# A change to a kernel

A Trainium2 kernel in raw Bass. Each change is traced through the code before it is run; then its result is given, and at the end why.

## The inputs

From the reference program:

~~~python
kernel_name = 'mk_conv_preact_d2_conv_nhwc256_f69d02'
~~~

The reference program's inputs, by name, type and shape:

~~~text
x: float32 [8, 64, 64, 256]
L0_conv_dw_w: float32 [3, 3, 1, 256]
L0_conv_dw_b: float32 [256]
L0_conv_om_w: float32 [256, 864]
L0_conv_om_b: float32 [864]
L0_conv_vp_w: float32 [256, 256]
L0_conv_vp_b: float32 [256]
L0_conv_op_w: float32 [256, 256]
L1_conv_kernel: float32 [3, 3, 256, 256]
L1_conv_bias: float32 [256]
~~~

## The kernel

This version passes the check below. Parts that the changes do not touch are left out, as marked.

~~~python
from contextlib import ExitStack
import concourse.bass as bass
import numpy as np
from concourse import mybir
F32 = mybir.dt.float32
BF16 = mybir.dt.bfloat16
ALU = mybir.AluOpType
ACT = mybir.ActivationFunctionType
AX_X = mybir.AxisListType.X
P = 128
H = W = 64
HW = H * W
C = 256
CH = C // P
G, GC = 32, 8
TAPS = 9
Q = P // G
QR = H // Q
SR = 4
STEPS = QR // SR
TOK = SR * W
WR = SR + 4
VR, VW = QR + 4, W + 4
D5 = 5
# ... lines 25 to 30 stand in the diff
GROUP = C // 32
KROWS, CB = 3 * 32, P // 32
FARTHEST = H - 1
EPS = 1e-5
def at_least(eng, sem, value):
    if not isinstance(value, int) or value > 0:
        eng.wait_ge(sem, value)
def bg_before(n, j):
    return n * BG_IMG + (0 if j == 0 else j * (DW_UNITS + V_UNITS) + V_UNITS)
def row_groups(j):
    return [0, 1] if j == 0 else [j + 1]
def shares(count, part, parts):
    return range(count * part // parts, count * (part + 1) // parts)
def layer0_stats(nc, x, consts, tables, NI):
    with ExitStack() as ctx:
        sb = lambda name, shape, dt=F32: ctx.enter_context(nc.sbuf_tensor(name, shape, dt))
        sem = lambda name: ctx.enter_context(nc.semaphore(name))
        xt = sb("st_x", [P, CH, HW])
        bs = sb("st_bs", [P, CH, HW // 512, 6])
        bs_all = sb("st_bs_all", [P, NI, CH * HW // 512 * 6])
        mv = sb("st_mv", [P, NI, CH, 2])
# ... lines 52 to 54 left out
        with nc.Block() as block:
            @block.sync
            def _(sp):
                def image(n):
                    for h in range(CH):
                        at_least(sp, half_summed[h], n)
# ... lines 61 to 66 left out
            def _(dve):
                def image(n):
                    for h in range(CH):
                        dve.wait_ge(x_loaded[h], (n + 1) * 16)
                        if h == 0:
                            at_least(dve, kept, n)
# ... lines 73 to 90 left out
def group_tables(nc, mv, consts, tables, NI, u):
    NS = NI * CH
    with ExitStack() as ctx:
        sb = lambda name, shape, dt=F32: ctx.enter_context(nc.sbuf_tensor(name, shape, dt))
        sem = lambda name: ctx.enter_context(nc.semaphore(name))
# ... lines 96 to 99 left out
        with nc.Block() as block:
            @block.vector
            def _(dve):
                dve_steps = [0]
                def after(ins):
                    dve_steps[0] += 1
                    ins.then_inc(v, 1)
# ... lines 107 to 114 left out
                after(nc.vector.tensor_tensor(var[:, :], flat[:, :, 1], mean[:, :], ALU.add))
                dve.wait_ge(pe_done, 2)
                after(nc.vector.tensor_scalar(var[:, :], ps[:, 1, 0:NS], EPS, None, ALU.add))
# ... lines 118 to 133 left out
def tap_rects(ky, kx):
    if ky == 0 and kx == 0:
        return [(0, 3, 0, 3)], []
    if ky == 0:
        return [(0, 3, 2, 3)], [(0, 3, 0, 2)]
    if kx == 0:
        return [(2, 3, 0, 3)], [(0, 2, 0, 3)]
    return [(2, 3, 2, 3)], [(0, 2, 0, 3), (2, 3, 0, 2)]
def layer0(nc, x, zeros, w_dram, x2, consts, tables, mv2, reach, NI):
    with ExitStack() as ctx:
        sb = lambda name, shape, dt=F32: ctx.enter_context(nc.sbuf_tensor(name, shape, dt))
        psum = lambda name, shape: ctx.enter_context(nc.psum_tensor(name, shape, F32))
        sem = lambda name: ctx.enter_context(nc.semaphore(name))
        win = sb("win", [P, CH, Q, WR, W])
        xdw = sb("xdw", [P, CH, Q, TOK])
        val = sb("val", [P, GC, VR, VW])
        hat = sb("hat", [P, 2, 2, 3, TOK])
        msk = sb("msk", [P, 2, TOK])
        over = sb("over", [P, 2, TOK], BF16)
        over_sum = sb("over_sum", [P, 2, TAPS])
        over_max = sb("over_max", [P, 1])
# ... lines 155 to 174 stand in the diff
        vpb = sb("vpb", [P, GC])
        mv_now = sb("mv_now", [P, CH, 2])
        gn = sb("gn", [P, 2, 2, CH])
        bs2 = sb("bs2", [P, CH, STEPS * 2, 6])
        ps_xy = psum("ps_xy", [P, 2, 2, TOK])
        ps_m = psum("ps_m", [P, 2, TOK])
        ps_bg = psum("ps_bg", [P, 2, 512])
        ps_add = psum("ps_add", [P, 3 * 2, TOK])
        weights_loaded, diag_made, val_zero = sem("weights_loaded"), sem("diag_made"), sem("val_zero")
        win_loaded, win_normed = sem("win_loaded"), sem("win_normed")
        tri_loaded, tri_normed, gn_spread = sem("tri_loaded"), sem("tri_normed"), sem("gn_spread")
        bg_full, bg_free = sem("bg_full"), sem("bg_free")
        om_full, om_free, msk_free = sem("om_full"), sem("om_free"), sem("msk_free")
        abs_done, w0_done, hat_full = sem("abs_done"), sem("w0_done"), sem("hat_full")
        mwy_done, prod_done, wadd_done = sem("mwy_done"), sem("prod_done"), sem("wadd_done")
        pv_full, add_done, add_out = sem("pv_full"), sem("add_done"), sem("add_out")
        vadd_done = sem("vadd_done")
        acc_sent, xres_loaded = sem("acc_sent"), sem("xres_loaded")
        pj_full, pj_added, stats2 = sem("pj_full"), sem("pj_added"), sem("stats2")
        gn_kept = sem("gn_kept")
        x2_stored, over_done, aggr2 = sem("x2_stored"), sem("over_done"), sem("aggr2")
        mv_kept = sem("mv_kept")
        WL = 16 * 10
        VALUES_AT = [2, 3, 4]
        PROJECT_AT = TAPS - 4
        LATE_DW = 5
# ... lines 201 to 209 left out
        def following(n, j):
            return (n, j + 1) if j < STEPS - 1 else (n + 1, 0)
# ... lines 212 to 215 left out
        def image(v, n):
            return v[n] if isinstance(n, int) else v[bass.ds(n, 1)].rearrange("n p h r w -> p (n h) r w")
        def window_edge(q, j):
            lo = QR * q + SR * j - 2
            return max(0, -lo), WR - max(0, lo + WR - H)
        with nc.Block() as block:
            @block.sync
            def _(sp):
                for dst, name in ((dww, "dww3"), (eye3, "eye3"), (dwb, "dwb"), (omw, "omw"), (omb, "omb"), (vpw, "vpw"),
# ... lines 225 to 228 left out
                for ky in range(3):
                    for c in range(CB):
                        sp.dma_start(gn_all[32 * ky:32 * ky + 32, c, :, :], tables[32 * c:32 * c + 32, 0:2, :])\
                            .then_inc(gn_spread, 16)
                def load_window(n, j):
                    if not (isinstance(n, int) and n == 0 and j == 0):
                        n0, j0 = previous(n, j)
                        sp.wait_ge(bg_full, bg_before(n0, j0) + V_UNITS * len(row_groups(j0)))
                    for q in range(Q):
                        lo, hi = window_edge(q, j)
                        if j > 0:
                            lo = SR
                        r0 = QR * q + SR * j - 2
# ... lines 242 to 247 left out
                def load_tri(n, j, h):
                    at_least(sp, bg_full, bg_before(n, j) if h == 0 else
                             bg_before(n, j) + V_UNITS * len(row_groups(j)) + DW_UNITS // 2)
                    for ky in range(3):
                        dst = tri[32 * ky:32 * ky + 32, :, :, :, :]
                        r0 = SR * j + ky - 1
                        src = image(x_v, n)[:, h].rearrange("(c p) r w -> p c r w", p=32)
                        for q in range(Q):
                            lo, hi = max(0, -(QR * q + r0)), min(SR, H - (QR * q + r0))
# ... lines 257 to 259 left out
                    if j == 0:
                        sp.dma_start(tri[0:32, :, 0, 0, :], zero_rows).then_inc(tri_loaded, 16)
                    elif j == STEPS - 1:
                        sp.dma_start(tri[64:96, :, Q - 1, SR - 1, :], zero_rows).then_inc(tri_loaded, 16)
                def send_acc(n, j):
                    s = STEPS * n + j
                    at_least(sp, x2_stored, 16 * Q * s)
                    sp.wait_ge(vadd_done, (SHIFTS) * (s + 1))
                    sp.wait_ge(add_out, s + 1)
                    for q in range(Q):
                        for h in range(CH):
                            g0 = G * q + h * (G // CH)
                            sp.dma_start(acc_t[:, h, q * TOK:(q + 1) * TOK], acc[g0:g0 + G // CH, :, :])\
                                .then_inc(acc_sent, 16)
                    for q in range(Q):
                        r0 = QR * q + SR * j
                        sp.dma_start(xres[:, :, q, :].rearrange("p h (r w) -> p h r w", w=W),
                                     image(x_v, n)[:, :, r0:r0 + SR, :]).then_inc(xres_loaded, 16)
                def store_x2(n, j):
                    s = STEPS * n + j
                    sp.wait_ge(stats2, 4 * (s + 1))
                    for q in range(Q):
                        r0 = QR * q + SR * j
                        sp.dma_start(image(x2_v, n)[:, :, r0:r0 + SR, :],
# ... lines 284 to 290 left out
                def step(n, j, first, last):
                    if not first:
                        send_acc(*previous(n, j))
                    n2, j2 = following(*following(n, j))
                    more = not (isinstance(n, int) and n == NI - 1 and j >= STEPS - 2)
                    if more:
                        load_window(n2, j2)
                    if not last:
                        load_tri(*following(n, j), 1)
                    if more:
                        load_tri(n2, j2, 0)
                    if not first:
                        store_x2(*previous(n, j))
                steps_of_images(sp, step, None)
                send_acc(NI - 1, STEPS - 1)
                store_x2(NI - 1, STEPS - 1)
                sp.wait_ge(x2_stored, 16 * Q * STEPS * NI)
            def loads_before(n, j):
                return n * (STEPS * Q + 2) + j * Q + (1 if j > 0 else 0)
            def tri_loads_before(n, j, h):
                each = lambda j: 3 * Q + (1 if j in (0, STEPS - 1) else 0)
                return n * 2 * sum(each(i) for i in range(STEPS)) + 2 * sum(each(i) for i in range(j)) + h * each(j)
            @block.scalar
            def _(act):
                act.wait_ge(weights_loaded, WL)
# ... lines 316 to 322 stand in the diff
                        .then_inc(gn_kept, 1)
                    nc.scalar.activation(gn_tri[:, j % 2, :, :],
                                         gn_all[:, :, :, bass.ds(n * CH, CH)].rearrange("p c s n -> p (c s) n"),
                                         ACT.Copy).then_inc(gn_kept, 1)
                    act.wait_ge(gn_kept, 2 * (STEPS * n + j + 1))
                    act.wait_ge(win_loaded, 16 * (loads_before(n, j) + n_loads))
                    for h in range(CH):
                        scale, shift = gn[:, j % 2, 0, h:h + 1], gn[:, j % 2, 1, h:h + 1]
                        parts = [(0, Q, SR, WR)]
                        if j == 0:
                            parts = [(0, 1, 2, WR), (1, Q, 0, WR)]
                        elif j == STEPS - 1:
                            parts = [(0, Q - 1, SR, WR), (Q - 1, Q, SR, WR - 2)]
                        for q0, q1, r0, r1 in parts:
                            v = win[:, h, q0:q1, r0:r1, :]
                            last = nc.scalar.activation(v, v, ACT.Identity, bias=shift, scale=scale)
                    last.then_inc(win_normed, 1)
                def normalise_tri(n, j, h):
                    act.wait_ge(tri_loaded, 16 * (tri_loads_before(n, j, h) + 3 * Q + (1 if j in (0, STEPS - 1) else 0)))
                    parts = [(0, KROWS, 0, Q, 0, SR)]
                    if j == 0:
                        parts = [(0, KROWS, 0, 1, 1, SR), (32, 64, 0, 1, 0, 1), (64, KROWS, 0, 1, 0, 1),
                                 (0, KROWS, 1, Q, 0, SR)]
                    elif j == STEPS - 1:
                        parts = [(0, KROWS, 0, Q - 1, 0, SR), (0, KROWS, Q - 1, Q, 0, SR - 1),
                                 (0, 64, Q - 1, Q, SR - 1, SR)]
                    for c in range(CB):
                        for p0, p1, q0, q1, r0, r1 in parts:
                            v = tri[p0:p1, c, q0:q1, r0:r1, :]
                            last = nc.scalar.activation(v, v, ACT.Identity, bias=gn_tri[p0:p1, j % 2, 2 * c + 1, h:h + 1],
                                                        scale=gn_tri[p0:p1, j % 2, 2 * c, h:h + 1])
                    last.then_inc(tri_normed, 1)
# ... lines 355 to 360 left out
                def keep_values(n, j, part, parts):
                    s = STEPS * n + j
                    if part == 0 and (not isinstance(s, int) or s > 2):
                        act.wait_ge(vadd_done, SHIFTS * (s - 2))
                    for i in shares(V_UNITS * len(row_groups(j)), part, parts):
# ... lines 366 to 368 left out
                            for c in (2 * cp, 2 * cp + 1):
                                src = ps_bg[:, par, (c % 2) * TOK:(c % 2 + 1) * TOK].rearrange("p (r w) -> p r w", w=W)
                                parts = [(0, P, 0, SR)]
                                if g == 0:
                                    parts = [(0, G, 2, SR), (G, 2 * G, 0, SR), (2 * G, P, 0, SR)]
                                elif g == STEPS:
                                    parts = [(0, 2 * G, 0, SR), (2 * G, 3 * G, 0, SR), (3 * G, P, 0, 2)]
                                for p0, p1, r0, r1 in parts:
                                    last = nc.scalar.activation(
                                        val[p0:p1, c, SR * g + r0:SR * g + r1, 2:2 + W], src[p0:p1, r0:r1, :],
                                        ACT.Identity, bias=vpb[p0:p1, c:c + 1])
                            last.then_inc(bg_free, 1)
                def hats(n, j, k):
# ... lines 382 to 384 left out
                    at_least(act, prod_done, t - 1)
# ... lines 386 to 388 left out
                        d, b, nb = ps_xy[:, par, a, :], omb[:, 2 * k + a:2 * k + a + 1], nomb[:, 2 * k + a:2 * k + a + 1]
                        nc.scalar.activation(hat[:, par, a, 1, :], d, ACT.Abs, bias=b).then_inc(abs_done, 1)
                    for a in range(2):
                        d, b, nb = ps_xy[:, par, a, :], omb[:, 2 * k + a:2 * k + a + 1], nomb[:, 2 * k + a:2 * k + a + 1]
                        nc.scalar.activation(hat[:, par, a, 0, :], d, ACT.Relu, bias=nb, scale=-1.0)
                        last = nc.scalar.activation(hat[:, par, a, 2, :], d, ACT.Relu, bias=b)
                    last.then_inc(om_free, 1)
                    act.wait_ge(abs_done, 1 + 2 * (t + 1))
                    if k == 0:
                        at_least(act, over_done, STEPS * n + j - 1)
                    nc.scalar.activation(over[:, :, :], hat[:, par, :, 1, :], ACT.Relu, bias=consts["minus1"][:, 0:1],
                                         accum_out=over_sum[:, j % 2, k:k + 1]).then_inc(w0_done, 1)
                    act.wait_ge(w0_done, t + 1)
                    nc.scalar.activation(hat[:, par, :, 1, :], hat[:, par, :, 1, :], ACT.Copy, bias=1.0,
                                         scale=-1.0).then_inc(hat_full, 1)
                def summed(n, j):
                    s = STEPS * n + j
                    act.wait_ge(add_done, SHIFTS * (s + 1))
                    at_least(act, acc_sent, 16 * CH * Q * s)
                    nc.scalar.activation(acc[:, 0:C_PE, :], ps_add[:, 0:C_PE, :], ACT.Copy).then_inc(add_out, 1)
                normalise(0, 0)
# ... lines 410 to 436 stand in the diff
            def _(pe):
                pe.wait_ge(weights_loaded, WL)
                pe.wait_ge(diag_made, CH * CB * 3)
                def depthwise(n, j, u):
                    h, qp = u // 2, u % 2
                    s = STEPS * n + j
                    if qp == 0:
                        pe.wait_ge(tri_normed, CH * s + h + 1)
                    if u >= 2 or (isinstance(s, int) and s < 2):
                        pe.wait_ge(bg_free, bg_before(n, j) + V_UNITS * len(row_groups(j)) + u - 1)
                    else:
                        pe.wait_ge(pj_added, 4 * (s - 2) + u + 3)
                    for kx in (1, 0, 2):
                        o0, o1 = max(0, 1 - kx), W - max(0, kx - 1)
                        for c in range(CB):
                            out = ps_bg[32 * c:32 * c + 32, u % 2, :].rearrange("p (q r w) -> p q r w", q=2, w=W)
                            src = tri[:, c, 2 * qp:2 * qp + 2, :, o0 + kx - 1:o1 + kx - 1]
                            mm = nc.tensor.matmul(out[:, :, :, o0:o1], diag[:, h, c, kx, :], src,
                                                  start=kx == 1, stop=kx == 2)
                    mm.then_inc(bg_full, 1)
                def values(n, j, i, ci):
                    g, cp, u = row_groups(j)[i // V_UNITS], i % V_UNITS, i
                    bank, c = u % 2, 2 * cp + ci
                    r0 = 0 if g == 0 else SR
                    if u == 0 and ci == 0:
                        pe.wait_ge(win_normed, STEPS * n + j + 1)
                    if ci == 0:
                        at_least(pe, bg_free, bg_before(n, j) + u - 1)
                    for h in range(CH):
                        for q in range(Q):
                            mm = nc.tensor.matmul(ps_bg[G * q:G * q + G, bank, ci * TOK:(ci + 1) * TOK],
                                                  vpw[:, h, c, :], win[:, h, q, r0:r0 + SR, :],
# ... lines 469 to 471 left out
                def offsets(n, j, k, part=None):
                    t = (STEPS * n + j) * TAPS + k
                    par = (j + k) % 2
                    for i in range(3) if part is None else [part]:
                        if i == 0:
                            if k == 0:
                                pe.wait_ge(bg_free, bg_before(*following(n, j)))
                            at_least(pe, om_free, t - 1)
                        comp = (2 * k, 2 * k + 1, 18 + k)[i]
                        dst = (ps_xy[:, par, 0, :], ps_xy[:, par, 1, :], ps_m[:, 0, :])[i]
                        if i == 2:
                            at_least(pe, msk_free, t)
# ... lines 484 to 488 left out
                        mm.then_inc(om_full, 1)
                def project(n, j, u, tail=False):
                    s = STEPS * n + j
                    oh, tb = u // 2, u % 2
                    if u == 0:
                        pe.wait_ge(acc_sent, 16 * CH * Q * (s + 1))
                    if tail or u >= 2:
                        at_least(pe, pj_added, 4 * s + u - 1)
                    else:
                        pe.wait_ge(bg_free, bg_before(*following(*following(*following(n, j)))) - DW_UNITS + u - 1)
                    for h in range(CH):
                        mm = nc.tensor.matmul(ps_bg[:, u % 2, :], opw[:, h, P * oh:P * oh + P],
                                              acc_t[:, h, 512 * tb:512 * tb + 512], start=h == 0, stop=h == CH - 1)
                    mm.then_inc(pj_full, 1)
                def all_values(n, j, part, parts):
                    for i in shares(V_UNITS * len(row_groups(j)), part, parts):
                        for ci in range(2):
                            values(n, j, i, ci)
                def ahead(n, j, i):
                    if i < DW_UNITS:
                        depthwise(n, j, i)
# ... lines 510 to 516 stand in the diff
                        offsets(n, j, k)
                        if not last:
                            if k in VALUES_AT:
                                all_values(*following(n, j), VALUES_AT.index(k), len(VALUES_AT))
                        if not first and k >= PROJECT_AT:
                            project(*previous(n, j), k - PROJECT_AT, last)
                    if not last:
                        ahead(*following(n, j), 0)
                        ahead(*following(n, j), 1)
                    for uv in range(SHIFTS):
                        if not last and uv in AT:
                            ahead(*following(n, j), AT[uv])
                        pe.wait_ge(pv_full, SHIFTS * s + uv + 1)
                        if uv == 0:
                            at_least(pe, add_out, s)
                        for c in range(0, C_PE, 2):
                            at = slice(c, min(c + 2, C_PE))
                            mm = nc.tensor.matmul(ps_add[:, at, :], consts["ident"][:, :], pv[:, uv % PBUF, at, :],
                                                  start=uv == 0, stop=uv == SHIFTS - 1)
                        mm.then_inc(add_done, 1)
                all_values(0, 0, 0, 1)
                for i in range(AHEAD):
                    ahead(0, 0, i)
                steps_of_images(pe, step, None)
                for u in range(4):
# ... lines 542 to 547 stand in the diff
                dve.wait_ge(weights_loaded, WL)
                for h in range(CH):
                    for c in range(CB):
                        for kx in range(3):
                            nc.vector.tensor_scalar(diag[:, h, c, kx, :], eye3[:, :], dww[:, h, c, kx:kx + 1], None,
                                                    ALU.mult).then_inc(diag_made, 1)
                nc.vector.memset(over_max[:, :], 0.0).then_inc(diag_made, 1)
                dve.wait_ge(diag_made, CH * CB * 3 + 1)
                def weights(n, j, first):
                    s = STEPS * n + j
                    ws = wsum[:, :, :, :]
                    at_least(dve, pv_full, SHIFTS * s)
                    def mask_rows(k):
                        t, par = TAPS * s + k, (j + k) % 2
                        dve.wait_ge(hat_full, t + 1)
                        nc.vector.tensor_tensor(mwy[:, par, :, :], hat[:, par, 1, :, :],
                                                msk[:, par, :].unsqueeze(1).to_broadcast([P, 3, TOK]), ALU.mult)\
                            .then_inc(mwy_done, 1)
                    def product(dst, k, rect):
                        a, b, c, d = rect
                        par = (j + k) % 2
                        shape = [P, b - a, d - c, TOK]
# ... lines 570 to 575 stand in the diff
                        ky, kx = k // 3, k % 3
# ... lines 577 to 588 stand in the diff
                        if k + 1 < TAPS:
                            mask_rows(k + 1)
# ... lines 591 to 597 stand in the diff
                            residual(*previous(n, j), k - PROJECT_AT)
                    dve.wait_ge(wadd_done, (TAPS - 1) * (s + 1))
                def sample(n, j, first):
                    s = STEPS * n + j
                    dve.wait_ge(bg_free, bg_before(*following(n, j)))
                    at_least(dve, acc_sent, 16 * CH * Q * s)
                    def multiply(uv):
                        u, v = uv // D5, uv % D5
                        at_least(dve, add_done, SHIFTS * s + uv - PBUF + 1) if not isinstance(s, int) or s > 0 or uv >= PBUF else None
                        w_in = wsum[:, u, v, :].rearrange("p (r w) -> p r w", w=W).unsqueeze(1)\
                            .to_broadcast([P, GC, SR, W])
                        nc.vector.tensor_tensor(pv[:, uv % PBUF, :, :].rearrange("p c (r w) -> p c r w", w=W),
                                                val[:, 0:GC, SR * j + u:SR * j + u + SR, v:v + W], w_in, ALU.mult)\
                            .then_inc(pv_full, 1)
                    def add(uv):
                        a = acc[:, C_PE:GC, :]
                        dve.wait_ge(pv_full, SHIFTS * s + uv + 1)
                        p = pv[:, uv % PBUF, C_PE:GC, :]
                        if uv == 0:
                            ins = nc.vector.tensor_copy(a, p)
                        else:
                            dve.wait_ge(vadd_done, SHIFTS * s + uv)
                            ins = nc.vector.tensor_tensor(a, a, p, ALU.add)
                        ins.then_inc(vadd_done, 1)
                    multiply(0)
                    for uv in range(SHIFTS):
                        if uv + 1 < SHIFTS:
                            multiply(uv + 1)
                        add(uv)
                        if uv == 0:
                            if j == 1 and not (isinstance(n, int) and n == 0):
# ... lines 629 to 631 left out
                def residual(n, j, u):
# ... lines 633 to 638 left out
                    nc.vector.tensor_tensor(v, ps_bg[:, u % 2, :], v, ALU.add).then_inc(pj_added, 1)
# ... lines 640 to 673 left out
def layer0_any_offset(nc, x, w_dram, x2, consts, tables, mv2, reach, NI):
# ... lines 675 to 678 left out
    with ExitStack() as ctx:
        sb = lambda name, shape, dt=F32: ctx.enter_context(nc.sbuf_tensor(name, shape, dt))
        sem = lambda name: ctx.enter_context(nc.semaphore(name))
# ... lines 682 to 684 left out
        xdw_step = xi[:, :, 0:Q * TOK].rearrange("p h (q t) -> p h q t", q=Q)
        prj = xi[:, :, Q * TOK:2 * Q * TOK].rearrange("p h (q t) -> p h q t", q=Q)
        off = sb("g_off", [P, 3, TAPS, TOK])
        wx = sb("g_wx", [P, TAPS, TOK])
        wy = sb("g_wy", [P, TAPS, TOK])
        rows = sb("g_rows", [P, GC, SR, PADH])
        acc = sb("g_acc", [P, GC, TOK])
        tmp = sb("g_tmp", [P, GC, TOK])
        acc_t = tmp[:, :, :].rearrange("p c t -> p (c t)").rearrange("p (h t) -> p h t", h=CH)
        xres = acc[:, :, :].rearrange("p c t -> p (c t)").rearrange("p (h q t) -> p h q t", h=CH, q=Q)
        w = sb("g_w", [P, TOK])
# ... lines 696 to 703 left out
        dww = sb("g_dww", [P, CH, TAPS])
# ... lines 705 to 742 left out
        with nc.Block() as block:
            @block.sync
            def _(sp):
                with sp.If(sp.value_load(flag[0:1, 0:1], min_val=0, max_val=1) > 0):
                    for dst, name in ((dww, "dww"), (dwb, "dwb"), (omw, "omw"), (omb, "omb"), (vpw, "vpw_c"),
# ... lines 748 to 752 left out
                    for h in range(CH):
                        for y in range(0, PADH, GC * SR):
                            k = min(GC * SR, PADH - y)
                            sp.dma_start(vpad_c[:, h, y:y + k, :], zero[:, 0:k, :]).then_inc(s_zeroed, 16)
                    sp.wait_ge(s_zeroed, 16 * CH * -(-PADH // (GC * SR)))
                    with sp.Fori(0, NI) as n:
# ... lines 759 to 765 left out
                        with sp.Fori(0, STEPS) as j:
                            with sp.Fori(0, 2 * R + 1) as u:
                                take(sp, rows_used, 1)
                                for q in range(Q):
                                    sp.dma_start(rows[G * q:G * q + G, :, :, :],
                                                 vpad_g[:, :, bass.ds(j * SR + u + QR * q, SR), :]).then_inc(rows_in, 16)
                            take(sp, acc_ready, 1)
                            for q in range(Q):
                                for h in range(CH):
                                    g0 = G * q + h * (G // CH)
                                    sp.dma_start(acc_t[:, h, q * TOK:(q + 1) * TOK], acc[g0:g0 + G // CH, :, :])\
# ... lines 777 to 779 left out
                            for q in range(Q):
                                sp.dma_start(xres[:, :, q, :],
                                             of_image(x_v, n)[:, :, bass.ds(j * TOK + QR * W * q, TOK)]).then_inc(xres_in, 16)
                            take(sp, x2_ready, 1)
                            for q in range(Q):
                                sp.dma_start(of_image(x2_v, n)[:, :, bass.ds(j * TOK + QR * W * q, TOK)],
# ... lines 786 to 823 left out
            def _(pe):
                with pe.If(pe.value_load(flag[0:1, 0:1], min_val=0, max_val=1) > 0):
                    pe.wait_ge(s_weights, 16 * 7)
                    with pe.Fori(0, NI) as n:
# ... lines 828 to 836 left out
                        with pe.Fori(0, STEPS) as j:
                            for u in range(27):
                                take(pe, dw_step if u == 0 else om_read, 1)
                                for h in range(CH):
                                    for q in range(Q):
                                        mm = nc.tensor.matmul(ps[G * q:G * q + G, 1, 0:TOK], omw[:, h, u, :],
# ... lines 843 to 853 left out
            def _(dve):
                def link(ins):
                    ins.then_inc(chain, 1)
                    take(dve, chain, 1)
                with dve.If(dve.value_load(flag[0:1, 0:1], min_val=0, max_val=1) > 0):
# ... lines 859 to 862 left out
                    dve.wait_ge(s_zeroed, 16 * CH * -(-PADH // (GC * SR)))
                    nc.vector.nop().then_inc(x_free, 1)
                    with dve.Fori(0, NI) as n:
                        take(dve, x_normed_d, 1)
                        for h in range(CH):
                            dst = xdw[:, h, :].rearrange("p (r w) -> p r w", w=W)
                            for k in range(TAPS):
                                src = xpad[:, h, k // 3:k // 3 + H, k % 3:k % 3 + W]
                                if k == 0:
                                    link(nc.vector.tensor_scalar(dst, src, dww[:, h, 0:1], dwb[:, h:h + 1],
                                                                 ALU.mult, ALU.add))
                                else:
                                    link(nc.vector.scalar_tensor_tensor(out=dst, in0=src, scalar=dww[:, h, k:k + 1],
                                                                        in1=dst, op0=ALU.mult, op1=ALU.add))
                        take(dve, v_kept, 1)
                        with dve.Fori(0, STEPS) as j:
                            for h in range(CH):
                                for q in range(Q):
                                    link(nc.vector.tensor_copy(xdw_step[:, h, q, :],
                                                               xdw[:, h, bass.ds(j * TOK + QR * W * q, TOK)]))
                            nc.vector.nop().then_inc(dw_step, 1)
                            for u in range(27):
                                take(dve, om_bank, 1)
                                if u < 2 * TAPS:
                                    k, axis = u // 2, u % 2
                                    shift = float((k % 3, k // 3)[axis] - 1)
                                    link(nc.vector.tensor_scalar(off[:, axis, k, :], ps[:, 1, 0:TOK], omb[:, u:u + 1],
                                                                 shift, ALU.add, ALU.add))
                                else:
                                    link(nc.vector.tensor_scalar(off[:, 2, u - 2 * TAPS, :], ps[:, 1, 0:TOK],
                                                                 omb[:, u:u + 1], None, ALU.add))
# ... lines 894 to 897 left out
                            with dve.Fori(0, 2 * R + 1) as u:
# ... lines 899 to 903 left out
                                link(nc.vector.scalar_tensor_tensor(out=wy[:, :, :], in0=wy[:, :, :], scalar=1.0,
                                                                    in1=off[:, 2, :, :], op0=ALU.add, op1=ALU.mult))
                                link(nc.vector.tensor_scalar(at_y[:, :], at_y[:, :], 1.0, None, ALU.add))
                                link(nc.vector.memset(at_x[:, :], float(-R)))
                                take(dve, rows_in, 16 * Q)
                                with dve.Fori(0, 2 * R + 1) as v:
# ... lines 910 to 913 left out
                                    link(nc.vector.scalar_tensor_tensor(out=wx[:, :, :], in0=wx[:, :, :], scalar=1.0,
                                                                        in1=wy[:, :, :], op0=ALU.add, op1=ALU.mult))
                                    link(nc.vector.tensor_reduce(w[:, :], wx[:, :, :].rearrange("p k t -> p t k"),
                                                                 AX_X, ALU.add))
                                    link(nc.vector.tensor_tensor(
# ... lines 919 to 921 left out
                                        .to_broadcast([P, GC, SR, W]), ALU.mult))
                                    link(nc.vector.tensor_tensor(acc[:, :, :], acc[:, :, :], tmp[:, :, :], ALU.add))
                                    link(nc.vector.tensor_scalar(at_x[:, :], at_x[:, :], 1.0, None, ALU.add))
# ... lines 925 to 927 left out
                            link(nc.vector.tensor_tensor(xres, xres, prj, ALU.add))
# ... lines 929 to 938 left out
def layer1(nc, x2, w_dram, out, consts, tables, NI):
# ... lines 940 to 944 left out
    with ExitStack() as ctx:
        sb = lambda name, shape, dt=F32: ctx.enter_context(nc.sbuf_tensor(name, shape, dt))
        sem = lambda name: ctx.enter_context(nc.semaphore(name))
# ... lines 948 to 974 left out
        QUARTERS = 4
# ... lines 976 to 984 left out
        def of_image(v, n):
            return v[n] if isinstance(n, int) else v[bass.ds(n, 1)].rearrange("n p h t -> p (n h) t")
        x2_v = x2.rearrange("n (h p) t -> n p h t", p=P)
        out_v = out.rearrange("n (h p) t -> n p h t", p=P)
        def pair(n, b):
            return n // 2 if isinstance(n, int) else (n - b) // 2
        with nc.Block() as block:
            @block.sync
            def _(sp):
# ... lines 994 to 998 left out
                def image(n, b, last):
                    for i in range(QUARTERS):
                        sp.wait_ge(added, UNITS * n + UNITS // QUARTERS * (i + 1))
                        at = slice(HW // QUARTERS * i, HW // QUARTERS * (i + 1))
                        sp.dma_start(of_image(out_v, n)[:, :, at], xb[:, b, :, at]).then_inc(stored, 16)
                    if isinstance(n, int) and n + 2 >= NI:
# ... lines 1005 to 1010 left out
            def _(act):
# ... lines 1012 to 1016 left out
                def sizes(n, b, t):
# ... lines 1018 to 1023 left out
                    if not isinstance(i, int) or i > 1:
# ... lines 1025 to 1029 left out
                def keep_beta(n, t):
                    act.wait_ge(beta_full, CHUNKS * n + t + 1)
                    at_least(act, box_done, CHUNKS * n)
# ... lines 1033 to 1057 left out
            def _(pe):
# ... lines 1059 to 1066 left out
                def mean_size(n, t):
                    i = CHUNKS * n + t
                    pe.wait_ge(halves_added, i + 1)
                    if not isinstance(i, int) or i > 1:
# ... lines 1071 to 1075 left out
                def image(n, b, last):
                    pe.wait_ge(signed, CH * (n + 1))
                    for u in range(UNITS):
                        t, oh = u // CH, u % CH
                        i = UNITS * n + u
                        if not isinstance(i, int) or i >= BANKS:
# ... lines 1082 to 1094 left out
            def _(pool):
                def image(n, b, last):
                    for u in range(UNITS):
# ... lines 1098 to 1100 left out
                        nc.gpsimd.tensor_tensor(v, v, res[:, u % BANKS, :], ALU.add).then_inc(added, 1)
                images(pool, image)
            @block.vector
            def _(dve):
# ... lines 1105 to 1116 left out
                def add_halves(n, t):
                    dve.wait_ge(sized, CHUNKS * n + t + 1)
                    nc.vector.tensor_tensor(size[:, t % 2, 0, :], size[:, t % 2, 0, :], size[:, t % 2, 1, :], ALU.add)\
                        .then_inc(halves_added, 1)
                def across(n, t):
                    dve.wait_ge(beta_out, CHUNKS * n + t + 1)
                    at_least(dve, box_done, CHUNKS * n)
                    r = slice(8 * t + 1, 8 * t + 9)
                    nc.vector.tensor_tensor(hsum[:, r, :], beta[:, r, 0:W], beta[:, r, 1:1 + W], ALU.add)\
                        .then_inc(hsum_done, 1)
                    dve.wait_ge(hsum_done, 2 * (CHUNKS * n + t) + 1)
                    nc.vector.tensor_tensor(hsum[:, r, :], hsum[:, r, :], beta[:, r, 2:2 + W], ALU.add)\
                        .then_inc(hsum_done, 1)
                def down(n, b, t):
                    i = CHUNKS * n + t
                    dve.wait_ge(hsum_done, 2 * (CHUNKS * n + min(t + 2, CHUNKS)))
                    if not isinstance(n, int) or n > 1:
                        dve.wait_ge(mult_done, UNITS * (n - 1))
                    dst = box[:, b, 8 * t:8 * t + 8, :]
                    nc.vector.tensor_tensor(dst, hsum[:, 8 * t:8 * t + 8, :], hsum[:, 8 * t + 1:8 * t + 9, :], ALU.add)\
                        .then_inc(box_half, 1)
                    dve.wait_ge(box_half, i + 1)
                    nc.vector.tensor_tensor(dst, dst, hsum[:, 8 * t + 2:8 * t + 10, :], ALU.add).then_inc(box_done, 1)
                def signs(n, b, m):
                    dve.wait_ge(x_loaded[b], 16 * (m + 1))
                    if not isinstance(n, int) or n > 1:
# ... lines 1143 to 1160 left out
                def image(n, b, last):
                    for u in range(UNITS):
# ... lines 1163 to 1169 left out
                        dve.wait_ge(box_done, CHUNKS * n + t + 1)
                        if not isinstance(i, int) or i >= BANKS:
                            dve.wait_ge(added, i - BANKS + 1)
                        nc.vector.tensor_tensor(res[:, u % BANKS, :].rearrange("p (r w) -> p r w", w=W),
                                                ps_c[u % BANKS][:, :, :], box[:, b, 8 * t:8 * t + 8, :], ALU.mult)\
                            .then_inc(mult_done, 1)
                        t = u - UNITS // 2
                        if t >= 1 and not last:
                            across(n + 1, t - 1)
                        if t >= 2 and not last:
                            down(n + 1, 1 - b, t - 2)
                    if not last:
                        across(n + 1, CHUNKS - 1)
                        down(n + 1, 1 - b, CHUNKS - 2)
                        down(n + 1, 1 - b, CHUNKS - 1)
                images(dve, image)
def layout(inputs, NI=8):
    f = lambda name: np.asarray(inputs[name])
    halves = lambda a: np.ascontiguousarray(a.reshape((CH, P) + a.shape[1:]).swapaxes(0, 1))
    per_block = lambda a: np.ascontiguousarray(np.tile(a, (Q, 1)))
    mean8 = np.kron(np.eye(P // GC), np.full((GC, GC), 1.0 / GC)).astype(np.float32)
# ... lines 1191 to 1199 stand in the diff
        "vpw": halves(f("L0_conv_vp_w").reshape(C, G, GC).swapaxes(1, 2)),
        "vpb": per_block(f("L0_conv_vp_b").reshape(G, GC)),
        "opw": halves(f("L0_conv_op_w")),
        "vpw_c": halves(f("L0_conv_vp_w")),
        "vpb_c": halves(f("L0_conv_vp_b")),
        "kernel": halves(f("L1_conv_kernel").reshape(TAPS, C, C).swapaxes(0, 1)),
        "bias": halves(f("L1_conv_bias")),
        "ident": np.eye(P, dtype=np.float32),
        "mean8": mean8,
        "mean256": np.full((P, P), 1.0 / C, np.float32),
        "zeros": np.zeros((P, CH, 2, W), np.float32),
    }
def program(nc, d, out, NI=8):
    x2 = nc.dram_tensor("x2", (NI, C, HW), F32, kind="Internal").ap()
    with ExitStack() as ctx:
        sb = lambda name, shape, dt=F32: ctx.enter_context(nc.sbuf_tensor(name, shape, dt))
        consts = {"ident": sb("ident", [P, P]), "mean8": sb("mean8", [P, P]),
                  "minus1": sb("minus1", [P, 1]), "spare": sb("spare", [P, 8])}
        tables = sb("tables", [P, 3, NI * CH])
        mv2 = sb("mv2", [P, NI, CH, 2])
        reach = sb("reach", [P, 1])
# ... lines 1221 to 1236 left out
def kernel(**inputs):
# ... lines 1238 to 1241 left out
    for name, a in layout(inputs).items():
        arrays[f"in_{name}_dram"] = a
        d[name] = nc.dram_tensor(f"in_{name}_dram", a.shape, mybir.dt.from_np(a.dtype), kind="ExternalInput").ap()
# ... lines 1245 to 1249 left out
    return np.ascontiguousarray(got.reshape(n, C, H, W).transpose(0, 2, 3, 1))
~~~

## The check

Each version is built for the chip and then run in the instruction-level simulator with its race detector on. The run must end, and the outputs must be finite and agree with the reference within bounds. A version can fail by a data race, a semaphore race, a deadlock, NaN or inf, wrong values, a read of memory that it has not written, or a refusal by the build. The simulator fills memory that was never written with NaN and refuses most reads of bytes that still belong to an earlier tile. The race detector takes semaphore waits and drains, with what follows from them, as order. Queue order serves between TensorE's matmuls and transposes, except in the row-tile case below; on another engine it does not order a compute instruction's write after an earlier compute instruction's read, whatever the distance. It also counts as data races, when nothing orders them, two engines on one PSUM bank and 32-partition quadrant, reads included; two matmuls from different row tiles of one tiling mode into one bank and quadrant; and two Pool instructions in which different Q7 cores both read or both write the same 16 partitions, the cores being counted from each operand's start partition. A wait on an engine's compute instruction covers its earlier compute instructions. Most reads of SBUF or PSUM bytes last written under another tensor's name are refused, padding included.

## Change 1, to the kernel above

~~~diff
--- before.py
+++ after.py
@@ -25,6 +25,8 @@
 SHIFTS = D5 * D5
 C_PE = 6
 PBUF = 4
+PROD_BUF = 1
+LATER = (SHIFTS - 1 - PROD_BUF) % PBUF
 DW_UNITS = 4
 V_UNITS = GC // 2
 BG_IMG = STEPS * DW_UNITS + (STEPS + 1) * V_UNITS
@@ -155,20 +157,19 @@
         mwy = sb("mwy", [P, 2, 3, TOK])
         wsum = sb("wsum", [P, D5, D5, TOK])
         pv = sb("pv", [P, PBUF, GC, TOK])
-        prod = pv[:, 2:PBUF, :, :].rearrange("p b c t -> p (b c t)")[:, 0:3 * 3 * TOK]\
-            .rearrange("p (a b t) -> p a b t", a=3, b=3)
+        prod = pv[:, PROD_BUF, :, :].rearrange("p c t -> p (c t)")
         acc = sb("acc", [P, GC, TOK])
         acc_t = sb("acc_t", [P, CH, Q * TOK])
         xres = sb("xres", [P, CH, Q, TOK])
-        tri = sb("tri", [KROWS, CB, Q, SR, W])
-        diag = sb("diag", [KROWS, CH, CB, 3, 32])
-        eye3 = sb("eye3", [KROWS, 32])
+        tri = sb("tri", [P, CB, Q, SR, W])
+        diag = sb("diag", [P, CH, CB, 3, 32])
+        eye3 = sb("eye3", [P, 32])
         gn_all = sb("gn_all", [KROWS, CB, 2, NI * CH])
         gn_tri = sb("gn_tri", [KROWS, 2, CB * 2, CH])
         omw = sb("omw", [P, CH, 27, G])
         vpw = sb("vpw", [P, CH, GC, G])
         opw = sb("opw", [P, CH, C])
-        dww = sb("dww", [KROWS, CH, CB, 3])
+        dww = sb("dww", [P, CH, CB, 3])
         dwb = sb("dwb", [P, CH])
         omb = sb("omb", [P, 27])
         nomb = sb("nomb", [P, 27])
@@ -316,7 +317,7 @@
                 act.wait_ge(gn_spread, 16 * 3 * CB)
                 nc.scalar.mul(nomb[:, :], omb[:, :], -1.0).then_inc(abs_done, 1)
                 act.wait_ge(abs_done, 1)
-                act.wait_ge(val_zero, 1)
+                act.wait_ge(val_zero, 2)
                 def normalise(n, j):
                     n_loads = Q + (1 if j in (0, STEPS - 1) else 0)
                     nc.scalar.activation(gn[:, j % 2, :, :], tables[:, 0:2, bass.ds(n * CH, CH)], ACT.Copy)\
@@ -410,27 +411,32 @@
                 normalise_tri(0, 0, 0)
                 keep_values(0, 0, 0, 1)
                 keep_depthwise(0, 0, 0)
+                normalise(0, 1)
                 normalise_tri(0, 0, 1)
                 keep_depthwise(0, 0, 1)
                 hats(0, 0, 0)
                 hats(0, 0, 1)
+                normalise_tri(0, 1, 0)
                 def step(n, j, first, last):
                     if not last:
                         n1, j1 = following(n, j)
-                        normalise(n1, j1)
+                        n2, j2 = following(n1, j1)
+                    more = not (isinstance(n, int) and n == NI - 1 and j >= STEPS - 2)
                     for k in range(2, TAPS):
                         hats(n, j, k)
                         if not last:
                             if k in VALUES_AT:
                                 keep_values(n1, j1, VALUES_AT.index(k), len(VALUES_AT))
-                            if k == VALUES_AT[-1]:
-                                normalise_tri(n1, j1, 0)
                     if not last:
                         keep_depthwise(n1, j1, 0)
+                        if more:
+                            normalise(n2, j2)
                         normalise_tri(n1, j1, 1)
                         keep_depthwise(n1, j1, 1)
                         hats(n1, j1, 0)
                         hats(n1, j1, 1)
+                        if more:
+                            normalise_tri(n2, j2, 0)
                     summed(n, j)
                 steps_of_images(act, step, None)
             @block.tensor
@@ -510,7 +516,7 @@
                     else:
                         offsets(n, j, (i - DW_UNITS) // 3, (i - DW_UNITS) % 3)
                 AHEAD = DW_UNITS + 2 * 3
-                AT = {LATE_DW: 2, LATE_DW + 1: 3} | {12 + i: DW_UNITS + i for i in range(6)}
+                AT = {LATE_DW: 2, LATE_DW + 1: 3} | {11 + 2 * i: DW_UNITS + i for i in range(6)}
                 def step(n, j, first, last):
                     s = STEPS * n + j
                     for k in range(2, TAPS):
@@ -542,6 +548,8 @@
                     project(NI - 1, STEPS - 1, u, True)
             @block.gpsimd
             def _(pool):
+                nc.gpsimd.memset(tri[KROWS:P, :, :, :, :], 0.0).then_inc(val_zero, 1)
+                pool.wait_ge(val_zero, 1)
                 nc.gpsimd.memset(val[:, :, :, :], 0.0).then_inc(val_zero, 1)
             @block.vector
             def _(dve):
@@ -570,6 +578,10 @@
                         return nc.vector.tensor_tensor(
                             dst, hat[:, par, 0, c:d, :].unsqueeze(1).to_broadcast(shape),
                             mwy[:, par, a:b, :].unsqueeze(2).to_broadcast(shape), ALU.mult)
+                    def in_prod(rect):
+                        a, b, c, d = rect
+                        at = 6 * TOK if a == 2 and d - c == 2 else 0
+                        return prod[:, at:at + (b - a) * (d - c) * TOK].rearrange("p (a b t) -> p a b t", a=b - a, b=d - c)
                     mask_rows(0)
                     for k in range(TAPS):
                         t = TAPS * s + k
@@ -577,12 +589,12 @@
                         new, old = tap_rects(ky, kx)
                         dve.wait_ge(mwy_done, t + 1)
                         if k == 1:
-                            at_least(dve, add_done, SHIFTS * s)
+                            at_least(dve, add_done, SHIFTS * s - LATER if not isinstance(s, int) or s > 0 else 0)
                             at_least(dve, vadd_done, SHIFTS * s)
                         if k > 1:
                             dve.wait_ge(wadd_done, (TAPS - 1) * s + k - 1)
-                        for a, b, c, d in old:
-                            product(prod[:, a:b, c:d, :], k, (a, b, c, d))
+                        for rect in old:
+                            product(in_prod(rect), k, rect)
                         for a, b, c, d in new:
                             ins = product(ws[:, ky + a:ky + b, kx + c:kx + d, :], k, (a, b, c, d))
                         ins.then_inc(prod_done, 1)
@@ -591,7 +603,7 @@
                         dve.wait_ge(prod_done, t + 1)
                         for a, b, c, d in old:
                             w = ws[:, ky + a:ky + b, kx + c:kx + d, :]
-                            ins = nc.vector.tensor_tensor(w, w, prod[:, a:b, c:d, :], ALU.add)
+                            ins = nc.vector.tensor_tensor(w, w, in_prod((a, b, c, d)), ALU.add)
                         if k > 0:
                             ins.then_inc(wadd_done, 1)
                         if not first and k >= PROJECT_AT:
@@ -1191,9 +1203,9 @@
     return {
         "x": np.ascontiguousarray(f("x")[:NI].reshape(NI, HW, C).swapaxes(1, 2)),
         "dww": halves(f("L0_conv_dw_w").reshape(TAPS, C).T),
-        "dww3": np.ascontiguousarray(f("L0_conv_dw_w").reshape(3, 3, CH, CB, 32).transpose(0, 4, 2, 3, 1)
-                                     .reshape(KROWS, CH, CB, 3)),
-        "eye3": np.tile(np.eye(32, dtype=np.float32), (3, 1)),
+        "dww3": np.pad(f("L0_conv_dw_w").reshape(3, 3, CH, CB, 32).transpose(0, 4, 2, 3, 1)
+                       .reshape(KROWS, CH, CB, 3), ((0, P - KROWS), (0, 0), (0, 0), (0, 0))),
+        "eye3": np.pad(np.tile(np.eye(32, dtype=np.float32), (3, 1)), ((0, P - KROWS), (0, 0))),
         "dwb": halves(f("L0_conv_dw_b")),
         "omw": halves(f("L0_conv_om_w").reshape(C, G, 27).swapaxes(1, 2)),
         "omb": per_block(f("L0_conv_om_b").reshape(G, 27)),
~~~

### Trace

1. The hunks, in order.
- Constants: `PROD_BUF = 1`, `LATER = (25 - 1 - 1) % 4 = 3`.
- Layer 0 buffers: `prod` becomes slot 1 of `pv` instead of slots 2 and 3; `tri`, `diag`, `eye3`, `dww` grow from 96 to 128 partitions.
- ACT: waits `val_zero` 2. `normalise` and `normalise_tri(..., 0)` move one step ahead, with two prologue calls.
- PE: `AT` spreads the six offset parts to uv 11, 13, ..., 21.
- Pool: a memset of `tri[96:128]`, a wait, then the memset of `val`.
- DVE: `in_prod` packs rectangles; the wait at k == 1 falls to `SHIFTS * s - LATER`.
- Layout: `dww3` and `eye3` padded with zeros.

2. Packing of `prod`. A slot holds GC * TOK = 8 * 256 = 2048 elements. For ky = 0 the old rectangle is (0,3,0,2): 6 TOK at 0. For kx = 0 it is (0,2,0,3): 6 TOK at 0. Otherwise there are (0,2,0,3) at 0..6 TOK and (2,3,0,2) with a == 2 and d - c == 2, at 6..8 TOK. The end is exactly 2048, with no overlap. The shapes [P, b-a, d-c, TOK] match those of `product` and of the `wsum` slice. The add reads after `prod_done` t + 1, carried by the last product and covering the earlier ones. The next tap rewrites after `wadd_done` 8s + k - 1.

3. Is slot 1 free at k == 1? Its last use in step s-1 is uv = 21, since 21 % 4 = 1. PE's read of it counts as `add_done` 25(s-1) + 22 = 25s - 3, which is the wait. DVE's own read is in `vadd_done` 25s, still waited. For s = 1 the values are 22 and 25; for s = 0 both are skipped. uv = 17 and earlier are lower counts.

4. The weaker wait used to cover other slots too. Which protects `multiply(0)`? Slot 0 was last used by uv = 24, needing `add_done` 25s, yet `multiply(0)` waits 25s + 0 - 4 + 1 = 25s - 3. This alone leaves PE's reads for uv = 22 to 24 open, and slot 0 is one of them. Another wait stands first in `sample`: `at_least(dve, acc_sent, 16 * CH * Q * s)`. Those increments come from `send_acc` of step s-1, issued after `sp.wait_ge(add_out, s)`, and `summed` issues that increment after `act.wait_ge(add_done, SHIFTS * (s + 1))` with s-1, hence 25s. Each step has Q * CH DMAs of 16, so the full count is exact. At s = 1: acc_sent 128 follows add_out 1, which follows add_done 25. The write to slot 0 is ordered.
Slots 2 and 3 belong to uv 22 and 23, and `multiply(2)` and `multiply(3)` wait 25s - 1 and 25s. Slot 1 is rewritten by `multiply(1)` after the closing `wadd_done` 8(s + 1) wait, so the reads of `prod` have ended.

5. The 128-row matmul in `depthwise`. `tri[:, c, ...]` and `diag[:, h, c, kx, :]` now both have 128 rows. Who writes rows 96 to 127? For `tri`, the Pool memset; the DMAs and activations stop at 96, so nothing else touches them. For `diag`, DVE multiplies padded `eye3` by padded `dww`, both zero. The product is 0 * 0, finite. PE waits `tri_normed`, ACT issued that after `val_zero` 2, and both memsets precede it. `diag_made` is still waited. The output stays at partitions 32c; K = 128 starts at row 0 like the neighbouring `values` matmuls, so no row-tile conflict appears. The reservation per partition does not depend on the row count, so there is no growth.

6. Pool. The first memset increments `val_zero` to 1, the wait holds the second, which brings it to 2. The value 2 is met in only one way. Pool writes SBUF, start partition 96, four free dims, within the 4-D layout. The regions are separate tensors. Any wait on `val_zero` in left-out lines cannot be judged.

7. Padding on the host: the array reshaped to (96, 2, 4, 3) gets four pad pairs, and `eye3` (96, 32) two. Results are fp32 (128, 2, 4, 3) and (128, 32), matching the tensors; array shapes follow into DRAM. The count WL of ten loads is unchanged.

8. ACT prologue. `normalise(0, 1)` waits `win_loaded` 16 * (5 + 4) = 144. `load_window(0, 1)` needs `bg_full` 8, the eight value units of step (0,0). ACT is past `keep_depthwise(0, 0, 0)`, so at least 10 units are full. SP's own prologue is left out; in `step` the window load comes before both tri loads. `normalise_tri(0, 1, 0)` needs `load_tri(0, 1, 0)`, which waits `bg_full` 12. Depthwise units 2 and 3 need `tri_normed` 2, given before the hats. No loop.

9. ACT in `step`, could it deadlock? At step (0,1), n2,j2 = (0,3). `normalise(0, 3)` needs the window load, whose wait is values of (0,2) full; PE does those at k = 2..4 and ACT has kept them. SP issues it after `send_acc(0, 0)`, whose `add_out` 1 is already given. Next, `normalise_tri(0, 2, 1)` needs `bg_full` past depthwise 0 and 1 of (0,2), issued before PE's uv loop. At the end `normalise_tri(0, 3, 0)` needs depthwise units 2 and 3 of (0,2), issued at uv 5 and 6. Their `bg_free` counts, base + 1 and base + 2, came from `keep_depthwise(0, 2, 0)`. `summed` follows, and PE's uv 7 to 24 do not wait for it.
`hats` of taps 0 and 1 need offset parts, now at uv 11 to 21; DVE's multiplies up to there wait only `add_done`, so PE arrives. Last steps: at j = 2 of the last image `more` is false on both SP and ACT; at j = 3 `not last` is false, so `n2` is not read.

10. Counts after the move. `gn_kept` still rises by 2 for s = 0, 1, 2, ...; `win_normed` by 1. `tri_normed` order is (0,0,0), (0,0,1), (0,1,0), (0,1,1): PE's CH * s + h + 1 gives 1, 2, 3, 4.

11. Early rewrite of `gn_tri[:, j2 % 2]`: its last reader is `normalise_tri(n, j, 1)`, the same parity. ACT queue order does not protect a write after a read. Between them stand `tri_normed`, PE's depthwise 2, `bg_full`, and ACT's keeping of that output; the `hats` also depend on offsets behind `bg_free` of those units. The intervening `normalise_tri(n1, j1, 1)` reads the other parity. `gn` is protected similarly by `win_normed`, PE values and the kept values. The window buffer is rewritten only after its values matmuls, by SP's `bg_full` wait.

12. Forecast: the riskiest access is `multiply(0)` writing slot 0 after the weakened wait, and `at_least(dve, acc_sent, 16 * CH * Q * s)` closes it through `add_out`. The zero rows, packing and reordered counts all agree. The remaining doubt lies in the omitted SP prologue and waits; a pass is expected.

Verdict before the run: it passes the check (chance of passing: 86 in 100).

### Result

The version passed the check.

## Why change 1 passed

A near version failed with a data race:

~~~text
RaceCondition: Serialization hazard (Pool instruction with Q7 core 0 writing SBUF partitions 96-111 then Pool instruction with Q7 core 6 writing SBUF partitions 96-111): the earlier instruction is Pool instruction #5 and engine Pool is only synchronized with Pool instructions through #4 when the current instruction issues; two Q7 cores both reading, or both writing, the same 16 SBUF partitions at the same time can corrupt data and hang the Pool engine (seen on trn2 hardware). Make the Pool engine wait for the earlier instruction's completion before it issues the current one.
Earlier instruction:
[cut]
~~~

From that version to this one:

~~~diff
--- before.py
+++ after.py
@@ -550,4 +550,5 @@
             def _(pool):
                 nc.gpsimd.memset(tri[KROWS:P, :, :, :, :], 0.0).then_inc(val_zero, 1)
+                pool.wait_ge(val_zero, 1)
                 nc.gpsimd.memset(val[:, :, :, :], 0.0).then_inc(val_zero, 1)
             @block.vector
~~~

The easiest place to break was the pair of Pool memsets. `memset(tri[KROWS:P, ...])` starts at partition 96, so its core 0 writes partitions 96-111. `memset(val[:, ...])` starts at partition 0, so its core 6 writes those same partitions. The tensors do not overlap in bytes, but two Q7 cores would write the same 16 partitions. By the same counting, cores 1 and 7 share 112-127.

The near version differs only by lacking `pool.wait_ge(val_zero, 1)`. Its message names cores 0 and 6 on 96-111, with Pool synchronized only through #4 while the earlier instruction is #5. The first memset's `.then_inc(val_zero, 1)` and that wait make it complete before the `val` memset issues.

The rule that decides the case, with cores counted from each operand's start, comes from the message and the stated check. The Trainium skill's GPSIMD engine reference adds that consecutive Pool instructions are no barrier between cores.

The other risks also close in the code. `prod` waits for `add_done` 25s - 3, the last PE read of slot 1, and `sample` waits for `acc_sent` before slot 0 is rewritten.

On a chip. No chip run of this version is shown, and a pass in the simulator leaves that open.

The trace in hindsight. The forecast was right, but the deciding place was merely touched in step 6. That step saw that "the wait holds the second", yet closed on "separate tensors" and never named the two cores on 96-111. Step 12 ranked `multiply(0)` riskiest.

Step 9 is false in "wait only `add_done`": `sample` first waits for `bg_free` and `acc_sent` 128s, both met by earlier work. Step 11 is false in "The intervening `normalise_tri(n1, j1, 1)`": it comes after `normalise(n2, j2)`; the one between is `normalise_tri(n1, j1, 0)`, also of the other parity.

Step 8 rested on left-out SP prologue lines, and steps 8, 9 and 11 on the left-out `keep_depthwise`. The pass settles these doubts for the simulator only.

To carry over. When a change adds a Pool memset on a partition slice beside another Pool instruction, count the Q7 cores from each operand's start partition, even for separate tensors. If different cores write the same 16 partitions, look for a completion wait between the two.
